# A change to a kernel

A Trainium2 kernel in raw Bass. Each change is traced through the code before it is run; then its result is given, and at the end why.

## The inputs

From the reference program:

~~~python
kernel_name = 'mk_recurrent_d2_jaxref_r4_9887a3'
~~~

The reference program's inputs, by name, type and shape:

~~~text
L0_attn_hidden_states: float32 [8, 1024, 256]
L0_attn_W_xz: float32 [256, 512]
L0_attn_W_dt: float32 [256, 256]
L0_attn_b_dt: float32 [256]
L0_attn_A_log: float32 [256, 16]
L0_attn_W_B: float32 [256, 16]
L0_attn_W_C: float32 [256, 16]
L0_attn_D_skip: float32 [256]
L0_attn_W_out: float32 [256, 256]
L0_attn_v_th: float32 [256]
L0_ffn_kernel: bfloat16 [256, 256]
L0_ffn_input_scale: float32 [1]
L0_ffn_kernel_scale: float32 [1]
L0_ffn_bias: bfloat16 [256]
L1_attn_Wq: float32 [128, 256]
L1_attn_bq: float32 [128]
L1_attn_Wk: float32 [128, 256]
L1_attn_bk: float32 [128]
L1_attn_Wv: float32 [128, 256]
L1_attn_bv: float32 [128]
L1_attn_Wa: float32 [1, 256]
L1_attn_ba: float32 [1]
L1_attn_Wb: float32 [1, 256]
L1_attn_bb: float32 [1]
L1_attn_Wg: float32 [128, 256]
L1_attn_bg: float32 [128]
L1_attn_Wo: float32 [256, 128]
L1_attn_bo: float32 [256]
L1_ffn_q_w: float32 [256, 256]
L1_ffn_q_b: float32 [256]
L1_ffn_k_w: float32 [256, 128]
L1_ffn_k_b: float32 [128]
L1_ffn_v_w: float32 [256, 128]
L1_ffn_v_b: float32 [128]
L1_ffn_o_w: float32 [256, 256]
L1_ffn_o_b: float32 [256]
L1_ffn_router_w: float32 [256, 8]
L1_ffn_router_b: float32 [8]
L1_ffn_w1: float32 [8, 256, 512]
L1_ffn_b1: float32 [8, 512]
L1_ffn_w2: float32 [8, 512, 256]
L1_ffn_b2: float32 [8, 256]
~~~

## The kernel

This version passes the check below. Parts that the changes do not touch are left out, as marked.

~~~python
from contextlib import ExitStack
import numpy as np
import concourse.bass as bass
from concourse import mybir
F32 = mybir.dt.float32
F32R = mybir.dt.float32r
BF16 = mybir.dt.bfloat16
I32 = mybir.dt.int32
U32 = mybir.dt.uint32
ALU = mybir.AluOpType
ACT = mybir.ActivationFunctionType
AX = mybir.AxisListType
B, T, D = 8, 1024, 256
N = B * T
P = 128
H = D // P
S = 16
TILE = 512
SUB = TILE // P
NT = N // TILE
NP = N // P
C = 128
NH, HD = 16, 8
E, FF = 8, 512
EPS = 1e-5
FP8_MAX_TIE = 464.0
LOG_A, LOG_G, BETA, EXP_G, NEG_EXP_G, TO_END_BETA, EXP_END = range(7)
# ... lines 28 to 44 left out
        self.sem, self.per, self.base, self.n = sem, per, 0, 0
# ... lines 46 to 55 left out
    def wait(self, eng):
        eng.wait_ge(self.sem, self.base + self.n)
# ... lines 58 to 61 left out
def one_ahead(eng, step, count=NT):
# ... lines 63 to 67 left out
def well_ahead(eng, step, count=NT):
# ... lines 69 to 77 left out
    def settle(self, eng):
        eng.sem_inc(self.settled, 1)
    def sb(self, name, shape, dt=F32):
        return self.ctx.enter_context(self.nc.sbuf_tensor(f"{self.phase}_{name}", shape, dt))
    def ps(self, name, shape, dt=F32):
        return self.ctx.enter_context(self.nc.psum_tensor(f"{self.phase}_{name}", shape, dt))
    def sem(self, name):
        return self.nc.alloc_semaphore(name=f"{self.phase}_{name}")
# ... lines 86 to 102 left out
        ident = m.sb("ident", [P, P])
        x, xn = ([m.sb(f"{n}{k}", [P, SUB, D]) for k in two] for n in ("x", "xn"))
        stats, mv = m.sb("stats", [P, SUB, 6]), m.sb("mv", [P, SUB, 2])
        ve, half, rstd = m.sb("ve", [P, SUB]), m.sb("half", [P, SUB]), m.sb("rstd", [P, SUB])
# ... lines 107 to 109 left out
        vb, mag, soft = m.sb("vb", [P, H, TILE]), m.sb("mag", [P, H, TILE]), m.sb("soft", [P, H, TILE])
# ... lines 111 to 115 left out
        ident_made, consts, rsin_ready = m.sem("ident_made"), m.sem("consts"), m.sem("rsin_ready")
# ... lines 117 to 130 left out
        def free(eng, sems, i, par):
            if not isinstance(i, int):
                eng.wait_ge(sems[par], (i - par) * 8)
            elif i >= 2:
                eng.wait_ge(sems[par], (i // 2) * 16)
# ... lines 136 to 146 left out
                def load(i, par):
                    sp.dma_start(x[par][:], x_in[i, :, :, :]).then_inc(x_loaded[par], 16)
                def store(i, par, ready, name, buf, sems):
                    sp.wait_ge(ready, i + 1)
                    m.settle(sp)
                    sp.dma_start(tile(name, i), buf[par][:]).then_inc(sems[par], 16)
# ... lines 153 to 200 left out
                def step(i, par):
                    pool.wait_ge(e8_ready, i + 1)
                    pool.tensor_tensor(r8[:], v8[:], e8[:], ALU.add).then_inc(r8_ready, 1)
                    pool.wait_ge(r8_ready, i + 1)
                    free(pool, xq_st, i, par)
                    pool.tensor_tensor(xq[par][:], r8[:], e8[:], ALU.subtract).then_inc(xq_ready, 1)
                    if not isinstance(i, int) or i + 2 < NT:
                        deviation(i + 2)
# ... lines 209 to 232 left out
                def maxima(i, par):
                    dve.wait_ge(xn_ready, i + 1)
                    dve.tensor_reduce(xmax[:, bass.ds(i * SUB, SUB)], xn[par][:], AX.X, ALU.max,
                                      apply_absolute_value=True).then_inc(max_ready, 1)
# ... lines 237 to 351 left out
def ssm_scan(nc, A):
    CHUNKS = T // P
    ROWS = 4
    MIXED = (2, 6, 10, 14)
# ... lines 356 to 358 left out
    with ExitStack() as ctx:
# ... lines 360 to 362 left out
        skip, ident = m.sb("skip", [P, H]), m.sb("ident", [P, P])
# ... lines 364 to 375 left out
        u_loaded, loaded = ([m.sem(f"{n}loaded{k}") for k in two] for n in ("u_", ""))
# ... lines 377 to 382 left out
        PER = S * H
        TURN = MIXED[2] * H
# ... lines 385 to 392 left out
        def unit(name, b, h):
            return A[name].rearrange("h p (b t) -> b h p t", t=T)[b, h, :, :]
# ... lines 395 to 403 left out
                def load(b, k):
                    for h in two:
                        sp.dma_start(dt[k][h][:], unit("dt_t", b, h)).then_inc(loaded[k], 16)
                        sp.dma_start(x[k][h][:], unit("x_t", b, h)).then_inc(loaded[k], 16)
# ... lines 408 to 413 left out
                def store(b, h):
                    sp.wait_ge(y_ready, b * H + (h + 1))
                    m.settle(sp)
                    sp.dma_start(unit("y_t", b, h), y[h][:]).then_inc(y_st, 16)
# ... lines 418 to 467 left out
                def turned(b, k, h):
                    act.wait_ge(u_turned, b * H + (h + 1))
                    act.activation(uT[k][:, :, h, :], psI[1 - h][:] if isinstance(b, int) and b == 0 else psI[h][:],
                                   ACT.Copy).then_inc(uT_ready, 1)
# ... lines 472 to 512 left out
                def turn(b, k, h, dst):
                    for c in range(CHUNKS):
                        last = pe.transpose(dst[:, c, :], u[k][h][:, c * P:(c + 1) * P], ident[:])
                    last.then_inc(u_turned, 1)
# ... lines 517 to 671 left out
                def store(i, par):
                    sp.wait_ge(x1_ready, i + 1)
                    m.settle(sp)
                    sp.dma_start(rows("x1", i), x1[par][:]).then_inc(x1_st[par], 16)
# ... lines 676 to 841 left out
        self.sem, self.names, self.at = sem, names, 0
    def done(self, ins, name):
        assert self.names[self.at % len(self.names)] == name, (self.names[self.at % len(self.names)], name)
        self.at += 1
        ins.then_inc(self.sem, 1)
    def wait(self, eng, turn, name):
        eng.wait_ge(self.sem, turn * len(self.names) + (self.names.index(name) + 1))
# ... lines 849 to 862 left out
        ident, half = m.sb("ident", [P, P]), m.sb("half", [P, SUB])
# ... lines 864 to 875 left out
        ident_made, half_made, moments_kept, moments_st = (m.sem(n) for n in ("ident", "half", "moments_kept", "moments_st"))
        loaded, tok_st, khat_st, gate_st, part_st = (
            [m.sem(f"{n}{k}") for k in two] for n in ("loaded", "tok_st", "khat_st", "gate_st", "part_st"))
        stats_ready, var_ready, ve_ready, rstd_ready, xn_ready = (m.sem(n) for n in ("stats", "var", "ve", "rstd", "xn"))
        turned, x_head, x_rest = m.sem("turned"), m.sem("x_head"), m.sem("x_rest")
# ... lines 881 to 886 left out
        def free(eng, sems, per, i, par):
            if not isinstance(i, int):
                eng.wait_ge(sems[par], (i - par) * 8 * per)
            elif i >= 2:
                eng.wait_ge(sems[par], (i // 2) * 16 * per)
# ... lines 892 to 907 left out
                def load(i, par):
                    sp.dma_start(x[par][:], rows("x1", i)).then_inc(loaded[par], 16)
# ... lines 910 to 980 left out
                def step(i, par, b):
                    if has(i, 2):
                        deviation(i + 2)
                    pool.wait_ge(part0_ready, i + 1)
                    free(pool, part_st, PART_DMAS, i, par)
                    pool.tensor_tensor(part[par][:, 1, :, :], qk[:], part[par][:, 0, :, :], ALU.subtract).then_inc(part1_ready, 1)
                    norm(i)
# ... lines 988 to 1030 left out
                def turn(i, par):
                    pe.wait_ge(xn_ready, SUB * i + SUB)
                    later(pe, x_rest, i)
                    for s in range(SUB):
                        for h in range(H):
                            last = pe.transpose(psT[:, h, s * P:(s + 1) * P], xn[par][:, s, h * P:(h + 1) * P], ident[:])
                    last.then_inc(turned, 1)
# ... lines 1038 to 1091 left out
                def collect(i, par, s):
                    dve.wait_ge(tok_psum, SUB * i + (s + 1))
                    if s == 0:
                        free(dve, tok_st, 4, i, par)
                    dve.tensor_tensor(tok[par][:, s, :, :], psTok[s % 2][:, :, 0:WIDE], btok[:], ALU.add).then_inc(tok_ready, 1)
# ... lines 1097 to 1127 left out
def delta_invert(nc, A):
    with ExitStack() as ctx:
        m = Memory(nc, ctx, "dv")
        TURNS = NT // 2
        ident, ones, tri, strict = (m.sb(n, [P, P]) for n in ("ident", "ones", "tri", "strict"))
# ... lines 1133 to 1135 left out
        mag, soft, la, be = (m.sb(n, [P, NP]) for n in ("mag", "soft", "la", "be"))
        g, gl, diff, dw = (m.sb(n, [P, NP]) for n in ("g", "gl", "diff", "dw"))
        dec = m.sb("dec", [P, NP, NDEC])
        W = [P, SUB, P]
# ... lines 1140 to 1144 left out
        nf, ntf, nb, ntb, x0 = ([m.sb(f"{n}{k}", W) for k in two] for n in ("nf", "ntf", "nb", "ntb", "x0"))
# ... lines 1146 to 1148 left out
        X = [[m.sb(f"X{k}{l}", W) for l in range(2)] for k in two]
        ps = [[m.ps(f"ps{k}{l}", W) for l in range(3)] for k in two]
        psF = [m.ps(f"psF{k}", W) for k in two]
        loaded = [m.sem(f"loaded{k}") for k in two]
# ... lines 1153 to 1170 left out
        def stored(eng, sem, t, per=1):
# ... lines 1172 to 1177 left out
        with nc.Block() as block:
# ... lines 1179 to 1181 left out
                def load(t):
                    for par in two:
                        last_turn(pe_f[par], sp, t, "qgT")
                        m.settle(sp)
                        i = t * 2 + par
                        sp.dma_start(kd[par][:], rows("kd", i)).then_inc(loaded[par], 16)
                        sp.dma_start(qd[par][:], rows("qd", i)).then_inc(loaded[par], 16)
# ... lines 1189 to 1256 left out
                        pool_f[par].done(pool.tensor_tensor(nb[par][:], nf[par][:], over_chunks(same[0][:]), ALU.mult), "nb")
# ... lines 1258 to 1340 left out
            def _(pe):
# ... lines 1342 to 1350 left out
                def turned(dst, src):
                    for s in range(SUB):
                        out = pe.transpose(dst[:, s, :], src[:, s, :], ident[:])
                    return out
# ... lines 1355 to 1447 left out
            def _(dve):
# ... lines 1449 to 1466 left out
                def parts(t, par, op, own, name):
                    for s in range(SUB):
                        ins = op(s)
# ... lines 1470 to 1545 left out
def delta_chunks(nc, A):
    G = B // SUB
    Q = 2 * G
    TURNS = T // P // 2
    with ExitStack() as ctx:
        m = Memory(nc, ctx, "dc")
        W = [P, SUB, P]
# ... lines 1553 to 1559 left out
        psK, psW, psWT, psA, psS, psO = (m.ps(n, W) for n in ("psK", "psW", "psWT", "psA", "psS", "psO"))
        psOut = m.ps("psOut", [P, SUB, D])
        weights, zeroed = m.sem("weights"), m.sem("zeroed")
        out_st = [m.sem(f"out_st{q}") for q in range(Q)]
        loaded = [m.sem(f"loaded{q}") for q in range(Q)]
# ... lines 1565 to 1568 left out
        def before(at, eng, turn, q, name, steps=1):
            if q >= steps:
                at[q - steps].wait(eng, turn, name)
            elif not isinstance(turn, int) or turn:
                at[q - steps + Q].wait(eng, turn - 1, name)
        def steps(eng, step, finish):
            for q in range(Q):
                step(0, q, (lambda q=q: finish(0, q - 1)) if q else lambda: None)
            with eng.Fori(1, TURNS) as turn:
                for q in range(Q):
                    step(turn, q, lambda: finish(turn, q - 1) if q else finish(turn - 1, Q - 1))
            finish(TURNS - 1, Q - 1)
        def place(name, c, g):
# ... lines 1582 to 1585 left out
            return A[name].rearrange("(b c) p d -> c p b d", b=B)[c, :, g * SUB:(g + 1) * SUB, :]
        with nc.Block() as block:
            @block.sync
            def _(sp):
# ... lines 1590 to 1592 left out
                with sp.Fori(0, TURNS) as turn:
                    for q in range(Q):
# ... lines 1595 to 1598 left out
                        for n in names:
                            sp.dma_start(buf[n][q][:], place(n, turn * 2 + q // G, q % G)).then_inc(loaded[q], 16)
# ... lines 1601 to 1604 left out
            def _(pool):
                for t_ in state + stateT:
                    pool.memset(t_[:], 0.0).then_inc(zeroed, 1)
                with pool.Fori(0, TURNS) as turn:
# ... lines 1609 to 1613 left out
            def _(act):
                def step(turn, q, _):
# ... lines 1616 to 1618 left out
                    for s in range(SUB):
                        ins = act.activation(wd[:, s, :], psW[:, s, :], ACT.Copy, scale=col[q][:, s, TO_END_BETA:TO_END_BETA + 1])
                        if s < SUB - 1:
                            ins.then_inc(act_own, 1)
                    act.wait_ge(act_own, (turn * Q + (q + 1)) * (SUB - 1))
                    act_at[q].done(ins, "wd")
                steps(act, step, lambda turn, q: None)
            @block.tensor
            def _(pe):
                pe.wait_ge(weights, 48)
                pe.wait_ge(zeroed, 2 * G)
                def each(dst, left, right, **flags):
                    flags = flags or dict(start=True, stop=True)
# ... lines 1632 to 1640 left out
                def step(turn, q, finish_last):
                    g = q % G
                    pe.wait_ge(loaded[q], turn * 128 + 128)
# ... lines 1644 to 1660 left out
                    pe_at[q].done(each(psS, wd, buf["kd"][q]), "s")
# ... lines 1662 to 1666 left out
                steps(pe, step, finish)
            @block.vector
            def _(dve):
                dve.wait_ge(weights, 48)
                dve.wait_ge(zeroed, 2 * G)
                def parts(turn, q, op, own, name):
                    for s in range(SUB):
                        ins = op(s)
                        if s < SUB - 1:
                            ins.then_inc(own, 1)
                    dve.wait_ge(own, (turn * Q + (q + 1)) * (SUB - 1))
                    dve_at[q].done(ins, name)
# ... lines 1679 to 1682 left out
                def finish(turn, q):
# ... lines 1684 to 1690 left out
                    elif not isinstance(turn, int) or turn:
                        dve.wait_ge(out_st[q + 2], turn * 16)
                    dve_at[q].done(dve.tensor_tensor(out[q % 2][:], psOut[:], over_chunks(bo[:]), ALU.add), "out")
                def step(turn, q, finish_last):
                    g = q % G
                    view = dec[:].rearrange("p (b c) f -> p b c f", b=B)
                    c = turn * 2 + q // G
                    if not isinstance(turn, int) or turn:
# ... lines 1699 to 1702 left out
                    dve.wait_ge(loaded[q], turn * 128 + 128)
# ... lines 1704 to 1715 left out
                    before(dve_at, dve, turn, q, "s", G)
                    parts(turn, q, scaled(q, state[g], state[g], EXP_END, psS), s_own, "s")
                    pe_at[q].wait(dve, turn, "o")
                    before(pe_at, dve, turn, q, "out")
                    dve_at[q].done(dve.tensor_tensor(og[:], psO[:], buf["gate"][q][:], ALU.mult), "og")
                steps(dve, step, finish)
def attention(nc, A):
    QUAD = 4
    ROWS = 3 * HD
    GROUP = P // 2
    MAXROW = GROUP - 2
    NQ = NH // QUAD
    KC = T // P
    NHALF = T // TILE
    UNITS = B * NQ
    MT = QUAD * KC
    BANKS = MT * NHALF
    GROUPS = BANKS // QUAD
    LEAD = 8
# ... lines 1735 to 1751 stand in the diff
        top = [m.sb(f"top{k}", [P, QUAD, KC]) for k in range(2)]
        top2 = m.sb("top2", [P, P])
        topT = m.sb("topT", [P, P])
        probs = m.sb("probs", [P, RING, TILE])
# ... lines 1756 to 1762 stand in the diff
        v_ready, scored, maxed = m.sem("v_ready"), m.sem("scored"), m.sem("maxed")
        top_at = Stages(m.sem("top_at"), "head", "rest")
        keyed, act_done = m.sem("keyed"), m.sem("act_done")
        summed, sums_ready = m.sem("summed"), m.sem("sums_ready")
        sums_st = [m.sem(f"sums_st{j}") for j in range(NHALF)]
        cleared = Cleared(m, A)
        LOADS = 4 * QUAD + 1
        split2 = top2[:, 0:2 * MT].rearrange("p (h k c) -> p k h c", h=QUAD, k=2)
        def rows_of(buf, h, first, n):
            return buf[GROUP * (h % 2) + first:GROUP * (h % 2) + first + n, h // 2, :]
        with nc.Block() as block:
            @block.sync
            def _(sp):
                def load(b, j):
                    for name, buf, both, one in (("qs", q4, 0, 2 * HD), ("ks", k4, HD, 0)):
                        src = A[name][b, j, :, :, :].rearrange("k (r h) t -> h (k r) t", h=QUAD)
                        for h in range(QUAD):
                            sp.dma_start(rows_of(buf[j], h, both, 2 * HD).bitcast(F32), src[h, :, :]).then_inc(loaded[j], 16)
# ... lines 1781 to 1848 stand in the diff
            @block.tensor
            def _(pe):
                pe.sem_inc(summed, GROUPS)
# ... lines 1852 to 2010 stand in the diff
FT = FF // P
TILES = 2 * N // TILE + E - 1
CB, NB = T // P, T // TILE
def products(pe, out, parts, start, stop):
    for n, (a, b) in enumerate(parts):
        last = pe.matmul(out, a, b, start=start and n == 0, stop=stop and n == len(parts) - 1)
    return last
def route(nc, A, K):
    with ExitStack() as ctx:
        m = Memory(nc, ctx, "er")
        two = range(2)
        wo, rw, rb = m.sb("wo", [P, D]), m.sb("rw", [P, H, E]), m.sb("rb", [P, E])
        ob, b1 = m.sb("ob", [P, H]), m.sb("b1", [P, E, FT])
        ident, before, ones = m.sb("ident", [P, P]), m.sb("before", [P, P]), m.sb("ones", [P, P])
        number, tilenum = m.sb("number", [P, E]), m.sb("tilenum", [P, TILES])
        resets = m.sb("resets", [P, E, CB])
        foT, obw, wr, bias = m.sb("foT", [P, H, P]), m.sb("obw", [P, H, P]), m.sb("wr", [P, E]), m.sb("bias", [P, E])
        RAWS = 3
# ... lines 2029 to 2037 left out
        top = m.sb("top", [P, NP, E])
# ... lines 2039 to 2043 left out
        count, tiles_of, until = m.sb("count", [P, E], I32), m.sb("tiles_of", [P, E]), m.sb("until", [P, E])
        allone = m.sb("allone", [P, E])
        passed, behind = m.sb("passed", [P, TILES, E]), m.sb("behind", [P, TILES, E])
        which, start = m.sb("which", [P, TILES]), m.sb("start", [P, TILES])
# ... lines 2048 to 2053 left out
        aon_ready, turned, rows_ready = m.sem("aon"), m.sem("turned"), m.sem("rows")
# ... lines 2055 to 2060 left out
        sums_of = A["ao"][:, HD, :].rearrange("h (g p c) -> g h p c", g=PARTS, c=SPAN)
# ... lines 2062 to 2077 left out
        with nc.Block() as block:
            @block.sync
            def _(sp):
                def values(i):
                    sp.dma_start(ao[i % 2][:, 0, :], ao_in[i, 0, :, :, :]).then_inc(ao_loaded[i % 2], 16)
                def inverses(i):
                    sp.wait_ge(inverse_st[i // AHEAD], 16)
                    sp.dma_start(ao[i % 2][:, 1, :], inverse_rows[i, :, :, :].to_broadcast([NH, HD, TILE])).then_inc(ao_loaded[i % 2], 16)
# ... lines 2086 to 2097 left out
                values(0)
                values(1)
# ... lines 2100 to 2107 left out
                for i in range(2, NT):
                    sp.wait_ge(aon_ready, i - 1)
                    m.settle(sp)
                    values(i)
# ... lines 2112 to 2117 left out
            def _(pool):
                identity(nc, pool, ident, consts)
                pool.memset(ones[:], 1.0).then_inc(consts, 1)
                pool.wait_ge(consts, 3)
                pool.affine_select(out=before[:], in_=ones[:], compare_op=ALU.is_gt, fill=0.0, base=0,
# ... lines 2123 to 2138 left out
                for b in range(B):
# ... lines 2140 to 2149 left out
            def _(act):
                def tile(i):
                    act.wait_ge(turned, i + 1)
                    act.activation(rows[:, i * SUB:(i + 1) * SUB, 0:P], psT[i % 2][:], ACT.Copy).then_inc(rows_ready, 1)
                def fold(e):
                    act.wait_ge(folded, e + 1)
                    act.activation(K.w1[0][:, e, :], psW[e % 2][:], ACT.Copy).then_inc(head1, 1)
                    act.wait_ge(raw_loaded[e % RAWS], 32 * (e // RAWS + 1))
                    act.activation(flat(K.w2[0][:, e, :, :]), flat(raw2[e % RAWS][:]), ACT.Copy).then_inc(head2, 1)
                def exponential(b):
                    act.wait_ge(sub_ready, b + 1)
                    act.activation(ex[:], lg[:], ACT.Exp).then_inc(ex_ready, 1)
                act.wait_ge(weights, 80)
                act.wait_ge(pe_fo, 1)
                act.activation(foT[:], psA[:, 0:H, :], ACT.Copy).then_inc(act_fo, 1)
                act.wait_ge(pe_wr, 1)
                act.activation(wr[:], psA[:, 2, 0:E], ACT.Copy).then_inc(act_wr, 1)
# ... lines 2167 to 2178 left out
            def _(pe):
# ... lines 2180 to 2191 left out
                def tile(i):
# ... lines 2193 to 2202 left out
                    last.then_inc(turned, 1)
# ... lines 2204 to 2222 left out
                def ranks(b):
                    pe.wait_ge(mask_ready, b + 1)
                    pe.matmul(rank[0], before[:], flat(mask[:]), start=True, stop=True)
                    pe.matmul(rank[1], ones[:], flat(mask[:]), start=True, stop=True).then_inc(ranked, 1)
# ... lines 2227 to 2243 left out
            def _(dve):
# ... lines 2245 to 2257 left out
                for h in range(H):
                    dve.tensor_scalar(obw[:, h, :], ones[:], ob[:, h:h + 1], None, ALU.mult).then_inc(obw_made, 1)
                dve.wait_ge(act_wr, 1)
                dve.tensor_tensor(bias[:], psA[:, 2, E:2 * E], rb[:], ALU.add).then_inc(bias_made, 1)
                def tile(i):
                    dve.wait_ge(ao_loaded[i % 2], 32 * (i // 2 + 1))
                    if i >= 2:
                        dve.wait_ge(turned, i - 1)
# ... lines 2266 to 2353 left out
def compute(nc, A, K):
    with ExitStack() as ctx:
# ... lines 2356 to 2358 left out
        name, slot = [m.sb(f"name{k}", [P, SUB, 2]) for k in two], [m.sb(f"slot{k}", [P, SUB], U32) for k in two]
        spare, pad = [m.sb(f"spare{k}", [P, SUB]) for k in two], m.sb("pad", [P, 3, SUB])
        ident = m.sb("ident", [P, P])
# ... lines 2362 to 2369 left out
        turned, x_head, x_rest = m.sem("turned"), m.sem("x_head"), m.sem("x_rest")
# ... lines 2371 to 2374 left out
        def at(ap, i):
# ... lines 2376 to 2388 left out
        with nc.Block() as block:
            @block.sync
            def _(sp):
                def load(i, par):
                    later(sp, turned, i - 1)
                    later(sp, named, i - 1)
                    m.settle(sp)
                    tile = sp.value_load(K.tile_at[0:1, bass.ds(i, 1)], min_val=0, max_val=NT * E + E - 1)
                    sp.dma_start(x[par][:], at(A["xs"], tile)).then_inc(x_loaded[par], 16)
                def step(i, par, ahead):
                    if ahead >= 3:
                        load(i + 3, 1 - par)
# ... lines 2401 to 2438 left out
                def step(i, par, ahead):
                    if ahead >= 2:
                        turn_head(i + 2, par)
                    if ahead >= 1:
                        hidden(i + 1, 1 - par)
# ... lines 2444 to 2450 left out
                def turn(i, par):
                    pe.wait_ge(x_loaded[par], (i - par) * 8 + 16)
                    later(pe, x_rest, i)
                    for s in range(SUB):
                        last = pe.transpose(psT[:, s, :], x[par][:, s, 0:P], ident[:])
                    last.then_inc(turned, 1)
# ... lines 2457 to 2477 left out
                def step(i, par, ahead):
                    if ahead >= 2:
                        turn(i + 2, par)
                    if ahead >= 1:
                        hidden(i + 1, 1 - par)
                    output(i, par)
# ... lines 2484 to 2523 left out
                def collect(i, par):
                    e = expert(i)
                    for half in two:
                        dve.wait_ge(out_psum, 2 * i + half + 1)
                        bias = K.b2[:, bass.ds(e, 1), :].to_broadcast([P, 2, D])
                        dve.tensor_tensor(y[par][:, 2 * half:2 * half + 2, :], psY[half][:], bias, ALU.add).then_inc(y_ready, 1)
# ... lines 2530 to 2567 left out
                def load(i):
                    k = i % BUFS
                    sp.dma_start(x1[k][:], rows(A["x1"], i)).then_inc(x_loaded[k], 16)
                    sp.dma_start(s1[k][:], rows(A["s1"], i)).then_inc(s_loaded[k], 16)
# ... lines 2572 to 2654 left out
        self.count = A["xs"].shape[0] // TILE
        self.per = self.count // ((B - 1) * (NH // 4))
        assert self.per * (B - 1) * (NH // 4) == self.count
    def make(self, eng):
        eng.memset(self.zeros[:], 0.0).then_inc(self.made, 1)
    def store(self, sp, u):
        for k in range(self.per):
            dst = self.rows.rearrange("(i s p) d -> i p s d", s=SUB, p=P)[u * self.per + k, :, :, :]
            sp.dma_start(dst, self.zeros[:]).then_inc(self.stored, 16)
    def wait(self, sp):
        sp.wait_ge(self.stored, 16 * self.count)
# ... lines 2666 to 2686 left out
        if phases is None or phase.__name__ in phases:
# ... lines 2688 to 2723 left out
~~~

## The check

Each version is built for the chip and then run in the instruction-level simulator with its race detector on. The run must end, and the outputs must be finite and agree with the reference within bounds. A version can fail by a data race, a semaphore race, a deadlock, NaN or inf, wrong values, a read of memory that it has not written, or a refusal by the build. The simulator fills memory that was never written with NaN and refuses most reads of bytes that still belong to an earlier tile.

## Change 1, to the kernel above

~~~diff
--- before.py
+++ after.py
@@ -1735,17 +1735,30 @@
     FIRST = 2
     TURN = 52
     HEADS, KEYED = (1, 0, 3, 2), (0, 2, 1, 3)
-    SLOTS, RING = 66, 24
-    at_slot = [n if n <= TURN else n + 1 for n in range(BANKS)]
-    turn_entry = TURN + 1
-    bank_at = dict(zip(at_slot, range(BANKS)))
-    NE = BANKS + 1
-    OPEN = 4
+    RING = 24
+    DIFF = 3
+    DIFF_HEAD = HEADS[DIFF]
+    score_at, diff_at, turn_at, entries = {}, {}, {}, 0
+    for v, t in [(0, t) for t in range(MT)] + [(1, t) for t in range(LEAD)]:
+        if t % QUAD == 1:
+            diff_at[v, t + 2], entries = entries, entries + 1
+    turn_at[0], entries = entries, entries + 1
+    for u in range(UNITS):
+        for s in range(MT):
+            for n in (2 * s, 2 * s + 1):
+                score_at[u, n], entries = entries, entries + 1
+                if n == TURN and u + 1 < UNITS:
+                    turn_at[u + 1], entries = entries, entries + 1
+            v, t = u + 1 + (s + LEAD) // MT, (s + LEAD) % MT
+            if v < UNITS and t % QUAD == 1:
+                diff_at[v, t + 2], entries = entries, entries + 1
     COLLECTED = (18 + LEAD, FIRST + LEAD)
     with ExitStack() as ctx:
         m = Memory(nc, ctx, "at")
         q4, k4 = ([m.sb(f"{n}{j}", [P, QUAD // 2, T], F32R) for j in range(NQ)] for n in ("q4", "k4"))
         ones = m.sb("ones", [2, QUAD // 2, T])
+        kn = [m.sb(f"kn{j}", [GROUP, TILE], F32R) for j in range(NQ)]
+        mag = [m.sb(f"mag{k}", [P, TILE]) for k in range(2)]
         vraw = [m.sb(f"vraw{j}", [P, KC, QUAD * HD]) for j in range(NQ)]
         v4 = [m.sb(f"v4{j}", [P, KC, QUAD, 32]) for j in range(NQ)]
         ident = m.sb("ident", [P, P])
@@ -1756,7 +1769,8 @@
         sums = [m.sb(f"sums{j}", [P, TILE]) for j in range(NHALF)]
         psM = [m.ps(f"psM{j}", [P, T]) for j in range(2)]
         psS, psV = [m.ps(f"psS{j}", [P, TILE]) for j in range(3)], m.ps("psV", [P, TILE])
-        ident_made, ready_made, filled = m.sem("ident_made"), m.sem("ready_made"), m.sem("filled")
+        ident_made, ones_made, top2_made = m.sem("ident_made"), m.sem("ones_made"), m.sem("top2_made")
+        zeroed, kn_ready = [m.sem(f"zeroed{j}") for j in range(NQ)], [m.sem(f"kn_ready{j}") for j in range(NQ)]
         loaded = [m.sem(f"loaded{j}") for j in range(NQ)]
         ones_in = m.sem("ones_in")
         top_in = [m.sem(f"top_in{j}") for j in range(NQ)]
@@ -1781,68 +1795,79 @@
                             sp.dma_start(rows_of(buf[j], h, one, HD).bitcast(F32), src[h, 0:HD, :]).then_inc(loaded[j], 16)
                     src = A["vf"].rearrange("(b c p) n -> b p c n", b=B, p=P)[b, :, :, j * QUAD * HD:(j + 1) * QUAD * HD]
                     sp.dma_start(vraw[j][:], src).then_inc(loaded[j], 16)
-                def maxima_rows(u, j, b):
-                    sp.wait_ge(act_done, u * NE + (turn_entry + 2 - NE) if not isinstance(u, int) or u else 1)
+                def maxima_rows(u):
+                    j = u % NQ
+                    sp.wait_ge(act_done, turn_at[u] + 1)
                     m.settle(sp)
                     for h in range(QUAD):
                         dst = rows_of(q4[j], h, MAXROW, 2).bitcast(F32).rearrange("k (c s) -> k c s", s=P)
                         sp.dma_start(dst, topT[2 * KC * h:2 * KC * (h + 1), :]).then_inc(top_in[j], 16)
-                def store(u, j, b, half):
+                def store(u, half):
+                    b, j = u // NQ, u % NQ
                     sp.wait_ge(sums_ready, u * NHALF + (half + 2))
                     m.settle(sp)
                     for h in range(QUAD):
                         dst = A["ao"].rearrange("h q (b s t) -> b h s q t", b=B, t=TILE)[b, j * QUAD + h, half, :, :]
                         sp.dma_start(dst, sums[half][32 * h:32 * h + 2 * HD, :]).then_inc(sums_st[half], 16)
                 for j in range(NQ):
-                    sp.wait_ge(ready_made, 2 * j + 3)
+                    sp.wait_ge(zeroed[j], 2)
                     m.settle(sp)
                     load(0, j)
+                sp.wait_ge(ones_made, 1)
+                m.settle(sp)
+                for j in range(NQ):
                     for group in range(2):
                         dst = k4[j][GROUP * group + MAXROW:GROUP * (group + 1), :, :].bitcast(F32)
                         sp.dma_start(dst, ones[:]).then_inc(ones_in, 16)
-                maxima_rows(0, 0, 0)
-                def sequence(b, final):
-                    for j in range(NQ):
-                        u = b * NQ + j
-                        store(u, j, b, 0)
-                        if not (final and j == NQ - 1):
-                            maxima_rows(u + 1, (j + 1) % NQ, b + (j + 1) // NQ)
-                        store(u, j, b, 1)
-                        if not final:
-                            load(b + 1, j)
-                            cleared.store(sp, u)
+                maxima_rows(0)
                 sp.wait_ge(cleared.made, 1)
-                with sp.Fori(0, B - 1) as b:
-                    sequence(b, False)
-                sequence(B - 1, True)
+                for u in range(UNITS):
+                    store(u, 0)
+                    if u + 1 < UNITS:
+                        maxima_rows(u + 1)
+                    store(u, 1)
+                    if u + NQ < UNITS:
+                        load(u // NQ + 1, u % NQ)
+                        cleared.store(sp, u)
                 cleared.wait(sp)
                 for half in range(NHALF):
                     sp.wait_ge(sums_st[half], UNITS * QUAD * 16 + 16)
                     m.settle(sp)
             @block.gpsimd
             def _(pool):
-                cleared.make(pool)
+                for j in range(2, NQ):
+                    pool.memset(k4[j][:].bitcast(F32), 0.0).then_inc(zeroed[j], 1)
+                    pool.memset(q4[j][:].bitcast(F32), 0.0).then_inc(zeroed[j], 1)
                 pool.memset(ident[:], 0.0).then_inc(ident_made, 1)
                 pool.wait_ge(ident_made, 1)
                 pool.affine_select(out=ident[:], in_=ident[:], compare_op=ALU.not_equal, fill=1.0, base=0,
                                    pattern=[[-1, P]], channel_multiplier=1).then_inc(ident_made, 1)
+                def negative_keys(b, j):
+                    pool.wait_ge(loaded[j], (b + 1) * 16 * LOADS)
+                    pool.tensor_scalar(kn[j][:], rows_of(k4[j], DIFF_HEAD, 0, GROUP)[:, TILE:T].bitcast(F32), -1.0, None,
+                                       ALU.mult).then_inc(kn_ready[j], 1)
+                def spread_values(b, j):
+                    pool.wait_ge(loaded[j], (b + 1) * 16 * LOADS)
+                    if b:
+                        pool.wait_ge(summed, ((b - 1) * NQ + j + 2) * GROUPS)
+                    pool.tensor_copy(v4[j][:, :, :, 0:HD], vraw[j][:].rearrange("p c (h r) -> p c h r", r=HD)).then_inc(v_ready, 1)
+                negative_keys(0, 0)
                 for j in range(NQ):
                     pool.memset(v4[j][:], 0.0).then_inc(v_ready, 1)
                     pool.wait_ge(v_ready, 2 * j + 1)
                     pool.memset(v4[j][:, :, :, HD:2 * HD], 1.0).then_inc(v_ready, 1)
                     pool.wait_ge(v_ready, 2 * j + 2)
-                def spread_values(b, j):
-                    pool.wait_ge(loaded[j], b * 16 * LOADS + 16 * LOADS)
-                    m.settle(pool)
-                    pool.tensor_copy(v4[j][:, :, :, 0:HD], vraw[j][:].rearrange("p c (h r) -> p c h r", r=HD)).then_inc(v_ready, 1)
+                for j in range(1, NQ):
+                    negative_keys(0, j)
                 for j in range(NQ):
                     spread_values(0, j)
-                with pool.Fori(1, B) as b:
+                cleared.make(pool)
+                for b in range(1, B):
                     for j in range(NQ):
-                        pool.wait_ge(summed, b * NQ * GROUPS + (j + 2 - NQ) * GROUPS)
+                        negative_keys(b, j)
                         spread_values(b, j)
-            def slot(j, v):
-                return (j * SLOTS + v) % RING
+            def slot(u, n):
+                return (u * BANKS + n) % RING
             def steps():
                 for s in range(FIRST, BANKS // 2 + FIRST):
                     yield s, s % (BANKS // 2), s // (BANKS // 2)
@@ -1852,159 +1877,159 @@
                 pe.wait_ge(ident_made, 2)
                 def tile_of(t):
                     return HEADS[t % QUAD], t // QUAD
-                def maxima(u, j, t, half):
-                    h, c = tile_of(t)
-                    if half == 0:
-                        if t > 1:
-                            pe.wait_ge(maxed, u * MT + (t - 1))
-                        elif not isinstance(u, int) or u:
-                            pe.wait_ge(maxed, u * MT + t - 1)
-                    ins = pe.matmul(psM[t % 2][:, half * TILE:(half + 1) * TILE],
+                def maxima(u, t, half):
+                    j, (h, c) = u % NQ, tile_of(t)
+                    if t % QUAD == DIFF and half == 0:
+                        return
+                    if half == (1 if t % QUAD == DIFF else 0) and u * MT + t > 1:
+                        pe.wait_ge(maxed, u * MT + t - 1)
+                    at = 0 if t % QUAD == DIFF else half
+                    ins = pe.matmul(psM[t % 2][:, at * TILE:(at + 1) * TILE],
                                     rows_of(q4[j], h, 0, MAXROW)[:, c * P:(c + 1) * P],
                                     rows_of(k4[j], h, 0, MAXROW)[:, half * TILE:(half + 1) * TILE], start=True, stop=True)
                     if half == NHALF - 1:
                         ins.then_inc(scored, 1)
-                def free(u, v):
-                    if v >= 3:
-                        pe.wait_ge(act_done, u * NE + (v - 1))
-                    elif v < 2 and (not isinstance(u, int) or u):
-                        pe.wait_ge(act_done, u * NE + v)
-                    elif isinstance(u, int) and not u:
-                        pe.wait_ge(act_done, 1)
-                def turn(u, needed):
-                    free(u, turn_entry)
-                    if needed:
-                        top_at.wait(pe, u + 1, "rest")
-                    pe.transpose(psS[turn_entry % 3][:, 0:P], top2[:], ident[:]).then_inc(keyed, 1)
-                def scores(u, j, n):
+                def free(e):
+                    if e >= 3:
+                        pe.wait_ge(act_done, e - 2)
+                def difference(u, t):
+                    j, (h, c), e = u % NQ, tile_of(t), diff_at[u, t]
+                    free(e)
+                    pe.wait_ge(kn_ready[j], u // NQ + 1)
+                    query = rows_of(q4[j], h, 0, MAXROW)[:, c * P:(c + 1) * P]
+                    pe.matmul(psS[e % 3][:], query, rows_of(k4[j], h, 0, MAXROW)[:, 0:TILE], start=True, stop=False)
+                    pe.matmul(psS[e % 3][:], query, kn[j][0:MAXROW, :], start=False, stop=True).then_inc(keyed, 1)
+                def turn(u):
+                    e = turn_at[u]
+                    free(e)
+                    top_at.wait(pe, u, "rest")
+                    pe.transpose(psS[e % 3][:, 0:P], top2[:], ident[:]).then_inc(keyed, 1)
+                def scores(u, n):
+                    j, e = u % NQ, score_at[u, n]
                     half, c, h = n // (KC * QUAD), n // QUAD % KC, KEYED[n % QUAD]
-                    v = at_slot[n]
-                    free(u, v)
-                    pe.matmul(psS[v % 3][:], rows_of(k4[j], h, 0, GROUP)[:, c * P:(c + 1) * P],
+                    free(e)
+                    pe.matmul(psS[e % 3][:], rows_of(k4[j], h, 0, GROUP)[:, c * P:(c + 1) * P],
                               rows_of(q4[j], h, 0, GROUP)[:, half * TILE:(half + 1) * TILE],
                               start=True, stop=True).then_inc(keyed, 1)
-                def values(u, j, g):
-                    half, c = g // KC, g % KC
-                    pe.wait_ge(act_done, u * NE + (at_slot[4 * g + 3] + 2))
+                def values(u, g):
+                    j, half, c = u % NQ, g // KC, g % KC
+                    pe.wait_ge(act_done, score_at[u, 4 * g + 3] + 1)
                     if c == 0:
                         pe.wait_ge(sums_ready, u * NHALF + (half + 1))
                     if g == 0:
                         pe.wait_ge(v_ready, u + (2 * NQ + 1))
                     for n, h in enumerate(KEYED):
-                        last = pe.matmul(psV[32 * h:32 * h + 32, :], v4[j][:, c, h, :], probs[:, slot(j, at_slot[4 * g + n]), :],
+                        last = pe.matmul(psV[32 * h:32 * h + 32, :], v4[j][:, c, h, :], probs[:, slot(u, 4 * g + n), :],
                                          start=(c == 0), stop=(c == KC - 1))
                     last.then_inc(summed, 1)
-                def step(u, j, b, s, last_unit, second_last):
-                    tile = s + LEAD
-                    ahead, t = 1 + tile // MT, tile % MT
-                    more = not (last_unit or (second_last and ahead == 2))
-                    mj, mb = (j + ahead) % NQ, b + (j + ahead) // NQ
+                def step(u, s):
+                    v, t = u + 1 + (s + LEAD) // MT, (s + LEAD) % MT
+                    more = v < UNITS
                     if more and t == 0:
-                        pe.wait_ge(loaded[mj], mb * 16 * LOADS + 16 * LOADS)
+                        pe.wait_ge(loaded[v % NQ], (v // NQ + 1) * 16 * LOADS)
                     for half in range(NHALF):
                         if more:
-                            maxima(u + ahead, mj, t, half)
+                            maxima(v, t, half)
                         n = 2 * s + half
-                        scores(u, j, n)
-                        if n == TURN:
-                            turn(u, not last_unit)
-                pe.wait_ge(loaded[0], 16 * LOADS)
-                for t in range(MT):
-                    for half in range(NHALF):
-                        maxima(0, 0, t, half)
-                pe.wait_ge(loaded[1], 16 * LOADS)
-                for t in range(LEAD):
-                    for half in range(NHALF):
-                        maxima(1, 1, t, half)
-                top_at.wait(pe, 0, "rest")
-                pe.transpose(psS[2][:, 0:P], top2[:], ident[:]).then_inc(keyed, 1)
+                        scores(u, n)
+                        if n == TURN and u + 1 < UNITS:
+                            turn(u + 1)
+                    if more and t % QUAD == 1:
+                        difference(v, t + 2)
+                for u, count in ((0, MT), (1, LEAD)):
+                    pe.wait_ge(loaded[u], 16 * LOADS)
+                    for t in range(count):
+                        for half in range(NHALF):
+                            maxima(u, t, half)
+                        if t % QUAD == 1:
+                            difference(u, t + 2)
+                turn(0)
                 pe.wait_ge(top_in[0], 16 * QUAD)
                 pe.wait_ge(ones_in, 2 * 16 * NQ)
                 for s in range(FIRST):
-                    step(0, 0, 0, s, False, False)
-                def sequence(b, final):
-                    for j in range(NQ):
-                        u = b * NQ + j
-                        last_unit = final and j == NQ - 1
-                        for s, at, over in steps():
-                            if not over:
-                                step(u, j, b, s, last_unit, final and j == NQ - 2)
-                            elif not last_unit:
-                                nj, nb = (j + 1) % NQ, b + (j + 1) // NQ
-                                if at == 0:
-                                    pe.wait_ge(top_in[nj], nb * 16 * QUAD + 16 * QUAD)
-                                step(u + 1, nj, nb, at, final and j == NQ - 2, final and j == NQ - 3)
-                            if s % 2:
-                                values(u, j, s // 2 - 1)
-                for b in range(B):
-                    sequence(b, b == B - 1)
+                    step(0, s)
+                for u in range(UNITS):
+                    for s, at, over in steps():
+                        if not over:
+                            step(u, s)
+                        elif u + 1 < UNITS:
+                            if at == 0:
+                                pe.wait_ge(top_in[(u + 1) % NQ], ((u + 1) // NQ + 1) * 16 * QUAD)
+                            step(u + 1, at)
+                        if s % 2:
+                            values(u, s // 2 - 1)
             @block.scalar
             def _(act):
                 act.sem_inc(sums_ready, 1)
                 for half in range(NHALF):
                     act.sem_inc(sums_st[half], 16)
-                def turned(u, e):
-                    act.wait_ge(keyed, u * NE + (e + 2))
-                    act.activation(topT[:], psS[turn_entry % 3][:, 0:P], ACT.Copy).then_inc(act_done, 1)
-                def exponentials(u, j, v):
-                    act.wait_ge(keyed, u * NE + (v + 2))
-                    if v - RING in bank_at:
-                        act.wait_ge(summed, u * GROUPS + (bank_at[v - RING] // QUAD + GROUPS + 1))
-                    elif v < RING and v - RING + SLOTS in bank_at:
-                        act.wait_ge(summed, u * GROUPS + (bank_at[v - RING + SLOTS] // QUAD + 1))
-                    act.activation(probs[:, slot(j, v), :], psS[v % 3][:], ACT.Exp).then_inc(act_done, 1)
-                def sequence(b, final):
-                    for j in range(NQ):
-                        u = b * NQ + j
-                        for e in range(OPEN, NE):
-                            if e == turn_entry:
-                                turned(u, e)
-                            else:
-                                exponentials(u, j, e)
-                        if not (final and j == NQ - 1):
-                            for e in range(OPEN):
-                                exponentials(u + 1, (j + 1) % NQ, e)
-                act.wait_ge(keyed, 1)
-                act.activation(topT[:], psS[2][:, 0:P], ACT.Copy).then_inc(act_done, 1)
-                for e in range(OPEN):
-                    exponentials(0, 0, e)
-                for b in range(B):
-                    sequence(b, b == B - 1)
+                def turned(u):
+                    e = turn_at[u]
+                    act.wait_ge(keyed, e + 1)
+                    act.activation(topT[:], psS[e % 3][:, 0:P], ACT.Copy).then_inc(act_done, 1)
+                def raised(u, t):
+                    e, k = diff_at[u, t], t // QUAD % 2
+                    act.wait_ge(keyed, e + 1)
+                    if u * MT + t >= 2 * QUAD:
+                        act.wait_ge(maxed, u * MT + t + 1 - 2 * QUAD)
+                    act.activation(mag[k][:], psS[e % 3][:], ACT.Relu).then_inc(act_done, 1)
+                def exponential(u, n):
+                    e, at = score_at[u, n], u * BANKS + n
+                    act.wait_ge(keyed, e + 1)
+                    if at >= RING:
+                        act.wait_ge(summed, (at - RING) // QUAD + 1 + GROUPS)
+                    act.activation(probs[:, slot(u, n), :], psS[e % 3][:], ACT.Exp).then_inc(act_done, 1)
+                for u, count in ((0, MT), (1, LEAD)):
+                    for t in range(DIFF, count, QUAD):
+                        raised(u, t)
+                turned(0)
+                for u in range(UNITS):
+                    for s in range(MT):
+                        for n in (2 * s, 2 * s + 1):
+                            exponential(u, n)
+                            if n == TURN and u + 1 < UNITS:
+                                turned(u + 1)
+                        v, t = u + 1 + (s + LEAD) // MT, (s + LEAD) % MT
+                        if v < UNITS and t % QUAD == 1:
+                            raised(v, t + 2)
             @block.vector
             def _(dve):
-                dve.memset(ones[:], 1.0).then_inc(ready_made, 1)
-                for j in range(NQ):
-                    dve.memset(k4[j][:].bitcast(F32), 0.0).then_inc(ready_made, 1)
-                    dve.memset(q4[j][:].bitcast(F32), 0.0).then_inc(ready_made, 1)
-                dve.memset(top2[:], 0.0).then_inc(ready_made, 1)
-                def maximum(u, j, t):
+                for j in range(2):
+                    dve.memset(k4[j][:].bitcast(F32), 0.0).then_inc(zeroed[j], 1)
+                    dve.memset(q4[j][:].bitcast(F32), 0.0).then_inc(zeroed[j], 1)
+                dve.memset(ones[:], 1.0).then_inc(ones_made, 1)
+                dve.memset(top2[:], 0.0).then_inc(top2_made, 1)
+                def maximum(u, t):
+                    h, c = HEADS[t % QUAD], t // QUAD
+                    at = top[u % 2][:, h, c:c + 1]
+                    if t % QUAD != DIFF:
+                        dve.wait_ge(scored, u * MT + (t + 1))
+                        dve.tensor_reduce(at, psM[t % 2][:], AX.X, ALU.max, negate=True).then_inc(maxed, 1)
+                        return
+                    dve.wait_ge(act_done, diff_at[u, t] + 1)
                     dve.wait_ge(scored, u * MT + (t + 1))
-                    h, c = HEADS[t % QUAD], t // QUAD
-                    dve.tensor_reduce(top[j % 2][:, h, c:c + 1], psM[t % 2][:], AX.X, ALU.max, negate=True).then_inc(maxed, 1)
-                def minus_max(u, j):
+                    raised = mag[t // QUAD % 2]
+                    dve.tensor_tensor_reduce(raised[:], psM[t % 2][:, 0:TILE], raised[:], -1.0, 3e38, ALU.add, ALU.min,
+                                             at).then_inc(maxed, 1)
+                def minus_max(u):
                     dve.wait_ge(maxed, u * MT + MT)
-                    if not isinstance(u, int):
-                        dve.wait_ge(act_done, u * NE + (turn_entry + 2 - 2 * NE))
-                    elif u:
-                        dve.wait_ge(act_done, (u - 2) * NE + turn_entry + 2 if u > 1 else 1)
-                    top_at.done(dve.tensor_copy(split2[:, 0, :, :].bitcast(F32R), top[j % 2][:]), "head")
+                    if u:
+                        dve.wait_ge(act_done, turn_at[u - 1] + 1)
+                    top_at.done(dve.tensor_copy(split2[:, 0, :, :].bitcast(F32R), top[u % 2][:]), "head")
                     top_at.wait(dve, u, "head")
-                    top_at.done(dve.tensor_tensor(split2[:, 1, :, :], top[j % 2][:], split2[:, 0, :, :], ALU.subtract), "rest")
+                    top_at.done(dve.tensor_tensor(split2[:, 1, :, :], top[u % 2][:], split2[:, 0, :, :], ALU.subtract), "rest")
                 def collect(u, half):
                     dve.wait_ge(summed, u * GROUPS + (GROUPS + KC * (half + 1)))
                     dve.wait_ge(sums_st[half], u * QUAD * 16 + 16)
                     dve.tensor_copy(sums[half][:], psV[:]).then_inc(sums_ready, 1)
-                def unit(u, j):
+                dve.wait_ge(top2_made, 1)
+                for u in range(UNITS):
                     for t in range(MT):
                         for half in range(NHALF):
-                            back = half + 1
-                            if t == COLLECTED[half] and (not isinstance(u, int) or u >= back):
-                                collect(u - back, half)
-                        maximum(u, j, t)
-                    minus_max(u, j)
-                dve.wait_ge(ready_made, 2 * NQ + 2)
-                for u in range(UNITS):
-                    unit(u, u % NQ)
+                            if t == COLLECTED[half] and u >= half + 1:
+                                collect(u - half - 1, half)
+                        maximum(u, t)
+                    minus_max(u)
                 collect(UNITS - 2, 1)
                 collect(UNITS - 1, 0)
                 collect(UNITS - 1, 1)
~~~

### Trace

1. The diff in order.
 - Constants: `SLOTS`, `at_slot`, `NE` and `OPEN` go. Tables `score_at`, `diff_at`, `turn_at` number every use of the three `psS` banks.
 - SBUF: `kn` (4 × [64, 512] F32R) and `mag` (2 × [128, 512]).
 - Semaphores: `ready_made` and `filled` go. `ones_made`, `top2_made`, `zeroed[j]`, `kn_ready[j]` come.
 - Sync: the loop is unrolled, and the DMAs of `ones` into `k4` move after all four loads.
 - Pool: zeroes `q4`/`k4` for j = 2, 3 and adds `negative_keys`. `cleared.make` moves later.
 - Tensor: the first half of every fourth maxima tile is dropped, and `difference` is added.
 - Scalar: `raised` (Relu into `mag`) is added and exponentials are renumbered.
 - Vector: a `tensor_tensor_reduce` handles each DIFF tile.

2. Space. `kn` adds 8 KiB per partition and `mag` 4 KiB. Visible buffers come to `q4`/`k4` 64, `ones` 8, `kn`+`mag` 12, `vraw` 4, `v4` 16, `probs` 48, `sums` 4 and small ones near 2, about 158 KiB against roughly 208 usable. PSUM is `psM` 4 banks, `psS` 3, `psV` 1: all eight, as before.

3. Do the tables match the order on PE and ACT? Startup gives diffs (0,3)…(0,31) e = 0..7, (1,3) e = 8, (1,7) e = 9, and `turn_at[0]` = 10. `score_at[0,0]` = 11 and `score_at[0,1]` = 12. At s = 1, t = 9, so (1,11) takes e = 15 after scores 13 and 14. PE issues scores, then `turn(u + 1)` at n = 52, then `difference`; ACT has the same nesting. PE runs steps 0, 1, then 2..31, then 0, 1 of the next unit, which is sequential. Each entry raises `keyed` and `act_done` once, so `keyed >= e + 1` is exact.

4. Reuse of `psS`: entry e waits `act_done >= e - 2`, meaning entry e-3 has been evacuated. For e = 3 that is 1, entry 0. This closes.

5. Reuse of `psM`: tile g = u*MT + t waits `maxed >= g - 1`, so tile g-2 has been read. A DIFF tile waits at half 1, its only matmul, and others at half 0. `scored` rises once per tile at half 1. For g = 3 the wait is 2, which covers tile 1 in `psM[1]`.

6. Is the arithmetic right? `psS` gets q·k_first + q·(−k_second), `Relu` makes max(a−b, 0), and `psM[:, 0:TILE]` holds b. Add, scale by −1.0, min gives −max(a, b), what `negate=True` gave. Only one tensor input is PSUM. The contraction uses partitions 0:62 on both sides, since head 2 lies at partition 0. The trainium skill does not say how this instruction orders its scale; the printed arguments fit.

7. `mag` reuse: (0,11) waits `maxed >= 4`, so tile 3, the previous user of `mag[0]`, is finished. DVE reads `mag` only after `act_done >= diff_at + 1`. Both directions hold.

8. Can it lock up? PE at (1,5) needs `maxed` 36, which needs raised(1,3) at entry 8, already issued, and that needs only `maxed >= 28`. `turn(0)` needs `minus_max(0)`, which waits only `maxed >= 32`. `minus_max(1)` waits `act_done >= 11`, the ACT turn. In a middle unit, `values(u, 0)` at s = 3 needs `sums_ready >= 2u + 1`; `collect(u - 1, 1)` sits before tile (u+1, 10), and its last group was issued by PE at s = 1. `values(u, 8)` at s = 19 needs `collect(u, 0)`, before tile 26 at s = 18. At the end, `v < UNITS` stops tiles, and the three tail collects finish. No cycle appears.

9. `probs`: slot `(u * BANKS + n) % 24` with `summed >= (at - 24) // 4 + 17`; for at = 24 this is 17, the initial 16 plus group 0. Exact. `topT` is rewritten by `turned(u + 1)` only after PE passed `top_in` for u, so its DMA has read it.

10. Reload of `q4`, `k4`, `vraw`: `load` follows `store(u, 1)`, which waits `sums_ready >= 2u + 3`. By then PE passed `kn_ready` and `v_ready` of that unit, so Pool's reads are over as well. Overwriting `kn[j]` at b ≥ 1 follows `loaded`, hence the old `difference` matmuls. Pool's wait in `spread_values(b, j)` is unit (b−1)*4+j complete. These close.

11. The first batch of `negative_keys` has a different neighbour. It reads `rows_of(k4[j], DIFF_HEAD, 0, GROUP)[:, TILE:T]`: partitions 0..63, plane 1, columns 512..1023. Who writes partitions 62 and 63? The zeroing memset, then `dst = k4[j][GROUP * group + MAXROW:GROUP * (group + 1), :, :]` with `sp.dma_start(dst, ones[:]).then_inc(ones_in, 16)`. For group 0 that is partitions 62..63, both planes, all 1024 columns. The two accesses overlap in 2 partitions × 512 words.

12. Does anything order them? Pool waits only `loaded[j] >= 16 * LOADS`, which counts `load` DMAs, not `ones_in`. Sync issues the ones DMA after `zeroed[j]` and `ones_made` and never waits on `kn_ready`. Pool's `zeroed[2]`, `zeroed[3]` increments precede the read, so they do not show that it finished. The loads were issued earlier by sync, but the Trainium skill states that DMAs on one queue are not ordered in completion; besides, `loaded` says nothing about a DMA issued after them. PE waits `ones_in`, but Pool's first `negative_keys` needs nothing from PE. For j = 0 the DMA may land before, during or after the read.

13. Is it harmful in value? `kn[j][0:MAXROW, :]` drops rows 62 and 63, and either 0 or 1 is finite, so results would be right. The conflict remains an unordered read and write of the same SBUF bytes. The same holds for j = 1..3 in batch 0. Later batches are safe, because their loads follow PE work behind `ones_in`.

14. Remaining: `zeroed[j] >= 2` covers both memsets on whichever engine makes them; `top2_made` precedes the split writes; `v_ready` reaches u + 9 in unit order. The left-out lines hold no Pool or sync code of this block, whose changed bodies are printed.

15. Forecast: counts, banks and values hold, while the Pool read of all 64 rows in the first batch is unordered against the ones DMA. The race detector should report it on `k4[0]` first. The doubt left is whether it counts this harmless overlap.

Verdict before the run: it fails with a data race (chance of passing: 17 in 100).

### Result

The version failed with a data race.

~~~text
RaceCondition: Single-core race (core 0)
WRITE(at_k40) without proper synchronization with prior op READ(at_k40) which is Pool instruction #570, but this WRITE is only synchronized with Pool instructions through #567. The current op is SDMA packets on HWDGE queue of SP (qSPDynamicHW) engines 0,1 (#1031 on engine 0).
Prior Instruction I-14517 :  PL TensorScalarPtr wait:S[at_loaded0]>=272 out=[dt.float32r@at_kn0_set:[[512, 64], [1, 512]]] in=[dt.float32@at_k40_set+1536:[[2048, 64], [1, 512]], -1] op0=AluOpType.mult reverse0=False op1=AluOpType.bypass reverse1=False apply_transpose=False is_tensor_scalar_addr=False is_scalar_tensor_tensor=False is_tensor_tensor_scan=False negate_second_output=False  update:S[at_kn_ready0]++1
Current Instruction I-13299 :  SP DMACopy out=[dt.float32@at_k40_set+126976:[[2048, 2], [1, 2048]]] in=[dt.float32@at_ones_set:[[2048, 2], [1, 2048]]] queue=qSPDynamicHW mode=Copy oob_is_err=True cce_op=AluOpType.bypass single_packet=False ant_dge_precooked=False  update:S[at_ones_in]+=16
~~~

## Trying a fix

Steps 11 and 12 found it: Pool's `READ(at_k40)` of 64 partitions, which starts on `at_loaded0` >= 272, meets the write of 2 partitions from `at_ones` that raises `at_ones_in`. Reading only `MAXROW` rows removes the overlap in every batch, and PE uses no more.

~~~diff
--- before.py
+++ after.py
@@ -1845,5 +1845,5 @@
                 def negative_keys(b, j):
                     pool.wait_ge(loaded[j], (b + 1) * 16 * LOADS)
-                    pool.tensor_scalar(kn[j][:], rows_of(k4[j], DIFF_HEAD, 0, GROUP)[:, TILE:T].bitcast(F32), -1.0, None,
+                    pool.tensor_scalar(kn[j][0:MAXROW, :], rows_of(k4[j], DIFF_HEAD, 0, MAXROW)[:, TILE:T].bitcast(F32), -1.0, None,
                                        ALU.mult).then_inc(kn_ready[j], 1)
                 def spread_values(b, j):
~~~

Pool now reads partitions 0 to 61 of `k4[j]`, while the DMA of `ones` writes 62 and 63. The last two rows of `kn[j]` stay unwritten, but `difference` reads only `kn[j][0:MAXROW, :]`, so no NaN enters. No count or space total changes. The risk left is a second fault later in the renumbered entries or in `tensor_tensor_reduce`, which the early race hid; the recount of the printed waits found none. Chance of passing: 86 in 100.

The patched version passed the check.

The run confirms that the race is gone and that no second fault shows in the simulator; the patched version was not run on a chip. The patch cures the fault: Pool reads no byte that the `ones` DMA writes. It adds no wait and gives up nothing of the change. Rows 62 and 63 of `kn[j]` remain allocated but are neither written nor read. `negative_keys` serves all four `j`, so no other printed place needs mending.

## Why change 1 failed

The deciding rule comes from the message: a write needs an order with every earlier access to its bytes, even where the bytes read are later dropped. The earlier kernel had the same ones DMA but no Pool reader of `k4`, and PE waits `ones_in` before its 64-row reads. By the code, a chip's outputs would not suffer: `difference` reads only `kn[j][0:MAXROW, :]`, so whatever landed in rows 62 and 63 is unused (not run on a chip).

The trace in hindsight. The trace reached the real cause. Steps 11 and 12 decided it and hold, and step 13 rightly found the values harmless. The result settles the doubt left in step 15: the detector does report an overlap whose data nobody uses, and on `at_k40`, as forecast. The patched version supports steps 3 to 10 in the simulator, including the reading of `tensor_tensor_reduce` in step 6; it settles nothing about a chip. The message does not show the races named for j = 1 to 3, and the patched version has none of them, since its read ends at row 61.

To carry over. When a change adds a reader of a buffer that several DMAs fill, compare its full partition range with each writer's, and check that every DMA whose rows it touches is ordered before or after the read, by a wait of its own or through another engine, even for rows whose results are later dropped.
